# A change to a kernel

A Trainium2 kernel in raw Bass. Each change is traced through the code before it is run; then its result is given, and at the end why.

## The inputs

From the reference program:

~~~python
kernel_name = 'mk_lm_tower_d2_tok_ids256_r4_02d4af'
~~~

The reference program's inputs, by name, type and shape:

~~~text
x: int32 [8, 512]
itok_BS_0_23: int32 [8, 512]
itok_BS_0_11: int32 [8, 512]
itok_BS_0_30: int32 [8, 512]
L0_tok_hw: float32 [4, 3]
L0_tok_ph: float32 [4, 3]
L0_tok_W1: float32 [24, 128]
L0_tok_b1: float32 [128]
L0_tok_W2: float32 [128, 64]
L0_tok_b2: float32 [64]
L0_tok_gamma: float32 [64]
L0_tok_beta: float32 [64]
L0_tok_Wres: float32 [24, 64]
L0_tok_bres: float32 [64]
L0_ffn_Wq_pk: float32 [64, 512]
L0_ffn_pk_keys: float32 [2, 64, 8, 32]
L0_ffn_Wq: float32 [64, 512]
L0_ffn_keys_table: float32 [32768, 64]
L0_ffn_values_table: float32 [32768, 64]
L0_ffn_Wo: float32 [512, 64]
L1_attn_W_in: float32 [512, 64]
L1_attn_W_g: float32 [512, 512]
L1_attn_b_g: float32 [512]
L1_attn_W_xp_f: float32 [48, 128]
L1_attn_W_xp_b: float32 [48, 128]
L1_attn_W_dt_f: float32 [128, 16]
L1_attn_b_dt_f: float32 [128]
L1_attn_W_dt_b: float32 [128, 16]
L1_attn_b_dt_b: float32 [128]
L1_attn_A_log_f: float32 [128, 16]
L1_attn_A_log_b: float32 [128, 16]
L1_attn_D_f: float32 [128]
L1_attn_D_b: float32 [128]
L1_attn_W_out: float32 [64, 256]
L1_ffn_Wg: float32 [64, 8]
L1_ffn_bg: float32 [8]
L1_ffn_bias: float32 [8]
L1_ffn_W1: float32 [8, 64, 128]
L1_ffn_b1: float32 [8, 128]
L1_ffn_W2: float32 [8, 128, 64]
L1_ffn_b2: float32 [8, 64]
~~~

## The kernel

This version passes the check below. Parts that the changes do not touch are left out, as marked.

~~~python
from contextlib import ExitStack
import concourse.bass as bass
from concourse import mybir
ALU = mybir.AluOpType
ACT = mybir.ActivationFunctionType
AX = mybir.AxisListType
F32 = mybir.dt.float32
BF16 = mybir.dt.bfloat16
I32 = mybir.dt.int32
U32 = mybir.dt.uint32
P = 128
D = 64
B, S = 8, 512
TILES = B * S // P
TPB = S // P
EPS = 1e-5
HARM, NPER = 3, 4
FD = NPER * 2 * HARM
GROUPS = 4
GTOK = B * S // GROUPS
TWO_PI = 6.283185307179586
ROUND = 12582912.0
PI_A, PI_B, PI_C = 6.28125, 0.0019350051879882812, 3.019916050561733e-07
PI_MAX = 3.1415925
HEADS = 8
NKEY = 64
TOPK = 16
KDIM = 32
ROWS = 2 * HEADS
CAND = [TOPK // (a + 1) for a in range(TOPK)]
NCAND = sum(CAND)
WIDE = sum(1 for n in CAND if n > 1)
LOW = -3.0e38
SLOTS = 4
RING = 8
XRING = 4
FOLD = TOPK // 2
LOOKUP = 2
ROUTE_STEPS = 12
ROUTING_STEPS = 3 + TPB * ROUTE_STEPS
ATTEND_STEPS = HEADS + 5
GATES_STEPS, OUT_STEPS, EXPERTS_STEPS = 8, 2, 12
DI, NST, RANK = 128, 16, 16
DIRECTION_STEPS = NST + 6
CHUNK_STEPS = TILES // 2 + 4
CHUNK_AFTER = 6
CHUNKS_BETWEEN = (B - 2) // (TPB - 1)
FIRST_TOWER_STEPS = (B - 2) * CHUNK_STEPS + (TPB - 1) * ATTEND_STEPS
TOWER_STEPS = TPB * ATTEND_STEPS + GATES_STEPS + 2 * DIRECTION_STEPS + OUT_STEPS + EXPERTS_STEPS
ATANH = (2.0, 0.6666632294654846, 0.4002459645271301, 0.27965158224105835, 0.28157779574394226)
EXP, EDIM = 8, 128
def program(nc, A, out):
    ctx = ExitStack()
    with ctx:
        def sb(name, shape, dt=F32):
            return ctx.enter_context(nc.sbuf_tensor(name, shape, dt))
        def sem(name):
            return ctx.enter_context(nc.semaphore(name))
        bank = [ctx.enter_context(nc.psum_tensor(f"bank{i}", [P, 512], F32)) for i in range(8)]
        h = sb("h", [P, TILES, D])
        xT = sb("xT", [D, XRING * S])
        idf = sb("idf", [P, P])
        idb = sb("idb", [P, P], BF16)
        causal = sb("causal", [P, P], BF16)
        cand_no = sb("cand_no", [P, NCAND])
        head_base = sb("head_base", [P, HEADS, TOPK])
        exp_no = sb("exp_no", [P, EXP])
        ones = sb("ones", [1, P])
        spread3 = sb("spread3", [P, 2 * NST], BF16)
        w_feat = sb("w_feat", [P, 5 + 128 + D])
        tW1, tWres = w_feat[:, 5:5 + 128], w_feat[:, 5 + 128:]
        tW2 = sb("tW2", [128, D])
        tb1 = sb("tb1", [P, 1])
        trow = sb("trow", [P, 4, D])
        wqpk = sb("wqpk", [D, ROWS * KDIM])
        keys = sb("keys", [P, 4, 4 * NKEY])
        wq = sb("wq", [D, HEADS * D])
        wo = sb("wo", [P, 4, D])
        winT = sb("winT", [D, 4 * DI])
        wgT = sb("wgT", [P, 4, 4 * DI])
        bg_m = sb("bg_m", [P, 4])
        wxpT = sb("wxpT", [P, 2, P])
        wdtT = sb("wdtT", [RANK, 2, DI])
        bdt = sb("bdt", [P, 2])
        negA = sb("negA", [P, 2, NST])
        Dskip = sb("Dskip", [P, 2])
        woutT = sb("woutT", [P, 2, D])
        eWg = sb("eWg", [D, EXP])
        ebias = sb("ebias", [P, 2, EXP])
        eW1 = sb("eW1", [D, EXP, EDIM])
        eb1 = sb("eb1", [P, EXP])
        eW2 = sb("eW2", [P, EXP, D])
        eb2 = sb("eb2", [1, EXP * D])
        rows = sb("rows", [P, SLOTS, TOPK, 2 * D])
        ids_ring = sb("ids_ring", [P, RING, HEADS * TOPK], U32)
        ids_now = sb("ids_now", [P, 2, HEADS * TOPK], U32)
        w_ring = sb("w_ring", [P, RING, HEADS * TOPK])
        qpkT = sb("qpkT", [P, 4, P])
        sim = sb("sim", [P, ROWS, NKEY])
        best = sb("best", [P, ROWS, TOPK])
        besti = sb("besti", [P, ROWS, TOPK], U32)
# ... lines 102 to 105 left out
        fpos = sb("fpos", [P, HEADS, TOPK], U32)
        fposf = sb("fposf", [P, HEADS, TOPK])
        look = sb("look", [P, LOOKUP * TOPK * NCAND])
        assert LOOKUP * TOPK * NCAND >= ROWS * NKEY
# ... lines 110 to 131 left out
        dt = sb("dt", [P, S])
        dtu = sb("dtu", [P, S])
        mwork = sb("mwork", [P, 8, S])
        dA = mwork[:, 0:2, :]
        hC = mwork[:, 2:4, :]
        dBu = mwork[:, 4, :]
        hst = mwork[:, 5, :]
        bc_rest = mwork[:, 6, :]
        dt_low = mwork[0:RANK, 7, :]
        sp_relu, sp_u, sp_w, sp_l = (mwork[:, i, :] for i in (0, 1, 2, 3))
        hid = mwork
        def norm_set(tag):
            return dict(
                xc=sb(f"xc_{tag}", [P, TPB, D]), sq=sb(f"sq_{tag}", [P, TPB, D]),
                s=sb(f"s_{tag}", [P, TPB]), v=sb(f"v_{tag}", [P, TPB]), y0=sb(f"y0_{tag}", [P, TPB]),
                t=sb(f"t_{tag}", [P, TPB]), r=sb(f"r_{tag}", [P, TPB]), l=sb(f"l_{tag}", [P, TPB]))
        NR, NM = norm_set("r"), norm_set("m")
        xt4 = dtu[0:D, :]
        lg = sb("lg", [P, TPB, EXP])
        lmax = sb("lmax", [P, TPB, 8])
        lidx = sb("lidx", [P, TPB, 8], U32)
        lidf = sb("lidf", [P, TPB, 8])
        tw = sb("tw", [P, 4, TPB])
        comb = sb("comb", [P, 2, TPB, EXP])
        ymix = sb("ymix", [P, TPB, D])
        hout = sb("hout", [P, TPB, D])
        half = [P, TILES // 2, D]
        f1 = xzg[:, :, :].rearrange("p c s -> p (c s)")[:, 0:TILES * (D + 1)].rearrange("p (t d) -> p t d", d=D + 1)
        F1 = -(-TILES * (D + 1) // S)
        esc = xzg[:, F1:F1 + 2, :]
        fT = mwork[0:D, :, :].rearrange("p c s -> p (c s)")
        uT = dtu[0:D + 1, :]
        stats = val[:, 0, :, :, :].rearrange("p j a d -> p (j a d)")
        NE = []
        for i in range(2):
            NE.append({x: stats[:, 16 * (7 * i + k):16 * (7 * i + k) + 16] for k, x in
                       enumerate(("s", "v", "y0", "t", "r", "l", "r1"))})
            for k, x in enumerate(("xc", "sq")):
                NE[i][x] = kT[:, k, :, :].rearrange("p c s -> p (c s)").rearrange("p (t d) -> p t d", d=D)[
                    :, TILES // 2 * i:TILES // 2 * (i + 1), :]
        feat = xz[:, 0:2, :].rearrange("p a s -> p (a s)")
        idsb = xz[:, 2:4, :].rearrange("p a s -> p (a s)").bitcast(I32)
        ang = gate[:, 0:2, :].rearrange("p a s -> p (a s)")
        turn = gate[:, 2:4, :].rearrange("p a s -> p (a s)")
        h1 = mwork[:, 1:3, :]
        loaded = sem("loaded")
        ids_in, w_feat_in = sem("ids_in"), sem("w_feat_in")
        consts = sem("consts")
        weights_zeroed = sem("weights_zeroed")
        angle_done, feat_done, scaled_feat = sem("angle_done"), sem("feat_done"), sem("scaled_feat")
        h1_ps, h1_sb, h2_ps, h2_read = sem("h1_ps"), sem("h1_sb"), sem("h2_ps"), sem("h2_read")
        t_var, t_rstd = sem("t_var"), sem("t_rstd")
        u_var, u_rstd, u_sq, u_rl2 = sem("u_var"), sem("u_rstd"), sem("u_sq"), sem("u_rl2")
        f_done, fT_ps, fT_sb = sem("f_done"), sem("fT_ps"), sem("fT_sb")
        mixed = sem("mixed")
        score_ps, score_exp, mix_sb = sem("score_ps"), sem("score_exp"), sem("mix_sb")
        mixT_ps, mixT_read, m_sq, m_rl2 = sem("mixT_ps"), sem("mixT_read"), sem("m_sq"), sem("m_rl2")
        r_var, r_rstd, r_x, r_xT_ps, r_xT = (sem("r_" + x) for x in ("var", "rstd", "x", "xT_ps", "xT"))
        q_ps, q_sb, sim_ps, sim_sb = sem("q_ps"), sem("q_sb"), sem("sim_ps"), sem("sim_sb")
        picked, shifted, exped, ids_ready = sem("picked"), sem("shifted"), sem("exped"), sem("ids_ready")
        landed = [sem(f"landed{i}") for i in range(SLOTS)]
        weighted, summed, kv_sb, kT_ps, kT_sb = (sem(x) for x in ("weighted", "summed", "kv_sb", "kT_ps", "kT_sb"))
        aq_ps, aq_sb = sem("aq_ps"), sem("aq_sb")
        a_s, a_max, a_exp, a_T, a_Tsb, a_o, a_norm = (sem("a_" + x) for x in ("s", "max", "exp", "T", "Tsb", "o", "norm"))
        ao_T, ao_sb, ao_ps, ao_h = sem("ao_T"), sem("ao_sb"), sem("ao_ps"), sem("ao_h")
        m_var, m_rstd, m_x, m_xT_ps, m_xT = (sem("m_" + x) for x in ("var", "rstd", "x", "xT_ps", "xT"))
        xz_ps, xz_sb, mean_in, gsh_ps, gsh_in, sig_e, act_in = (
            sem(x) for x in ("xz_ps", "xz_sb", "mean_in", "gsh_ps", "gsh_in", "sig_e", "act_in"))
        xd_ps, xd_sb, dt_ps, sp_e, dt_in = (sem(x) for x in ("xd_ps", "xd_sb", "dt_ps", "sp_e", "dt_in"))
        bc_in = sem("bc_in")
        B_ps, C_ps, dA_in, dBu_in, scanned, hC_in, y_ps = (
            sem(x) for x in ("B_ps", "C_ps", "dA_in", "dBu_in", "scanned", "hC_in", "y_ps"))
        y_in, m_out_ps, m_done = sem("y_in"), sem("m_out_ps"), sem("m_done")
        e_var, e_rstd, e_x, e_xT_ps, e_xT = (sem("e_" + x) for x in ("var", "rstd", "x", "xT_ps", "xT"))
        lg_ps, lg_read, top_d, top_e, hid_ps, hid_sb, y2_ps, y2_read, e_done = (
            sem(x) for x in ("lg_ps", "lg_read", "top_d", "top_e", "hid_ps", "hid_sb", "y2_ps", "y2_read", "e_done"))
        stored = sem("stored")
        block = ctx.enter_context(nc.Block())
        def count(n):
            return max(n, 0) if isinstance(n, int) else n
        def t_is(b, j, t):
            return isinstance(b, int) and b * TPB + j == t
        def folds(b):
            return isinstance(b, int) and b == 0
        def idle(steps):
            for _ in range(steps):
                yield
        def schedule(eng, all_tokens, hand_over, sums, route_norm, route, attend, gates, direction, mix_out, experts):
            weigh, add_up, turn_kT = sums
            def routing(b):
                yield from route_norm(b)
                for j in range(TPB):
                    yield from route(b * TPB + j)
            def mamba_experts(b):
                yield from gates(b)
                for d in range(2):
                    yield from direction(b, d, (b + 1) * TPB)
                yield from mix_out(b)
                yield from experts(b)
            def tower(b):
                yield from attend(b - 1, TPB - 1, (ao_h, b * TPB - 1))
                yield from gates(b - 1)
                yield from direction(b - 1, 0, b * TPB)
                yield from attend(b, 0, (y_in, 2 * b - 1))
                yield from direction(b - 1, 1, b * TPB + 1)
                yield from mix_out(b - 1)
                yield from attend(b, 1, (m_done, b))
                yield from experts(b - 1)
                yield from attend(b, 2, (y2_read, b * TPB))
            def first_tower():
                q = 2
                for i in range(TPB - 1):
                    for _ in range(CHUNKS_BETWEEN):
                        yield from all_tokens(q, (ao_h, i))
                        q += 1
                    yield from attend(0, i, (mixT_read, q))
            def evenly(steps, units=TPB * HEADS):
                return [steps * (u + 1) // units - steps * u // units for u in range(units)]
            def weave(lines, u):
                for line, steps in lines:
                    for _ in range(steps[u]):
                        next(line)
            def batch(b, *lines):
                for u in range(TPB * HEADS):
                    j, hd = divmod(u, HEADS)
                    if u == 0 and not t_is(b, j, 0):
                        turn_kT(b - 1, TPB - 1, 3)
                    elif u > 0 and u % 2 == 0:
                        turn_kT(*((b, j, hd // 2 - 1) if hd > 0 else (b, j - 1, 3)))
                    weigh(b, j, hd)
                    weave(lines, u)
                    add_up(b, j, hd)
            def many(*stages):
                for stage in stages:
                    yield from stage
            for _ in all_tokens(0, (consts, 1)):
                pass
            beside = all_tokens(1, (consts, 1))
            lines = [(beside, evenly(CHUNK_STEPS - CHUNK_AFTER, ROUTE_STEPS + 3)),
                     (many(route_norm(0), route(0)), evenly(ROUTE_STEPS + 3, ROUTE_STEPS + 3))]
            for u in range(ROUTE_STEPS + 3):
                weave(lines, u)
            hand_over(0, 0)
            for _ in beside:
                pass
            batch(0, (first_tower(), evenly(FIRST_TOWER_STEPS)),
                  (many(*(route(t) for t in range(1, TPB)), routing(1)), evenly((TPB - 1) * ROUTE_STEPS + ROUTING_STEPS)))
            with eng.Fori(1, B - 1) as b:
                batch(b, (tower(b), evenly(TOWER_STEPS)), (routing(b + 1), evenly(ROUTING_STEPS)))
            behind = TOWER_STEPS - ATTEND_STEPS
            last = attend(B - 1, TPB - 1, (ao_h, B * TPB - 1))
            batch(B - 1, (tower(B - 1), evenly(behind, (TPB - 1) * HEADS) + [5, 5, ATTEND_STEPS - 10] + [0] * 5),
                  (last, [0] * (TPB - 1) * HEADS + [0, 0, 0, 3, 2, 0, 2, 0]))
            turn_kT(B - 1, TPB - 1, 3)
            for _ in many(last, mamba_experts(B - 1)):
                pass
        settled = {}
        def settle(eng):
            if eng not in settled:
                settled[eng] = sem(f"settled{len(settled)}")
            eng.sem_inc(settled[eng], 1)
        def bc(ap, shape, axis):
            return ap.unsqueeze(axis).broadcast_to(shape)
        n_loads = []
        @block.sync
        def _(sp):
            def load(dst, src):
                sp.dma_start(dst, src).then_inc(loaded, 16)
                n_loads.append(1)
            sp.sem_inc(stored, 16)
            sp.dma_start(idsb, A["ids_by_feature"]).then_inc(ids_in, 16)
            sp.dma_start(w_feat[:], A["feature_weights"]).then_inc(w_feat_in, 16)
            load(tW2[:], A["L0_tok_W2"])
            load(tb1[:], A["L0_tok_b1"].unsqueeze(1))
            for i, name in enumerate(("L0_tok_b2", "L0_tok_gamma", "L0_tok_beta", "L0_tok_bres")):
                load(trow[:, i, :], bc(A[name], [P, D], 0))
            load(wqpk[:], A["L0_ffn_Wq_pk"])
            load(wq[:], A["L0_ffn_Wq"])
            load(wo[:], A["L0_ffn_Wo"].rearrange("(c p) n -> p c n", p=P))
            load(winT[:], A["W_inT"])
            load(wgT[:], A["W_gT"].rearrange("(c p) n -> p c n", p=P))
            load(bg_m[:], A["b_gT"])
            sp.wait_ge(weights_zeroed, 1)
            for d, s in enumerate("fb"):
                load(wxpT[:, d, 0:RANK], A["W_xpT_" + s][:, 0:RANK])
                for i in range(1, 4):
                    load(wxpT[:, d, 2 * NST * i:2 * NST * (i + 1)], A["W_xpT_" + s][:, RANK:RANK + 2 * NST])
                load(wdtT[:, d, :], A["W_dtT_" + s])
                load(bdt[:, d:d + 1], A["L1_attn_b_dt_" + s].unsqueeze(1))
                load(negA[:, d, :], A["L1_attn_A_log_" + s])
                load(Dskip[:, d:d + 1], A["L1_attn_D_" + s].unsqueeze(1))
            load(woutT[:], A["W_outT"].rearrange("(c p) n -> p c n", p=P))
            load(eWg[:], A["L1_ffn_Wg"])
            load(ebias[:, 0, :], bc(A["L1_ffn_bg"], [P, EXP], 0))
            load(ebias[:, 1, :], bc(A["L1_ffn_bias"], [P, EXP], 0))
            load(eW1[:], A["L1_ffn_W1"].rearrange("e d f -> d e f"))
            load(eb1[:], A["eb1T"])
            load(eW2[:], A["L1_ffn_W2"].rearrange("e f d -> f e d"))
            load(eb2[:], A["L1_ffn_b2"].rearrange("e d -> (e d)").unsqueeze(0))
            for g in range(4):
                load(keys[32 * g:32 * g + 32, :, NKEY * g:NKEY * g + NKEY],
                     A["keysT"].rearrange("(c g) d k -> g d c k", g=4)[g])
            out_v = out.rearrange("b s d -> (b s) d").rearrange("(t p) d -> p t d", p=P)
            with sp.Fori(0, B) as b:
                sp.wait_ge(e_done, b + 1)
                sp.dma_start(out_v[:, bass.ds(b * TPB, TPB), :], hout[:]).then_inc(stored, 16)
                sp.wait_ge(stored, 16 * b + 32)
                settle(sp)
        LOADS = len(n_loads)
        @block.gpsimd
        def _(pool):
            pool.memset(idf[:], 0.0)
            pool.memset(idb[:], 0.0)
            pool.memset(causal[:], 0.0)
# ... lines 346 to 356 left out
            pool.iota(cand_no[:], pattern=[[1, NCAND]], base=0, channel_multiplier=0,
                      allow_small_or_imprecise_dtypes=True)
            pool.iota(exp_no[:], pattern=[[1, EXP]], base=0, channel_multiplier=0,
                      allow_small_or_imprecise_dtypes=True)
            pool.iota(head_base[:], pattern=[[NKEY * NKEY, HEADS], [0, TOPK]], base=0, channel_multiplier=0,
                      allow_small_or_imprecise_dtypes=True).then_inc(consts, 1)
            with pool.Fori(0, TILES // 2) as t2:
                for u in range(2):
                    t = t2 * 2 + u
                    pool.wait_ge(ids_ready, t + 1)
                    for hd in range(HEADS):
                        pool.wait_ge(summed, t * HEADS + hd + 1)
                        settle(pool)
                        for k in range(TOPK):
                            c = hd * TOPK + k
# ... lines 372 to 376 left out
        def _(pe):
            mm = pe.matmul
            pe.wait_ge(consts, 1)
            def hidden(n):
                c, g = divmod(n, GROUPS)
                r = slice(32 * g, 32 * g + FD)
                pe.wait_ge(h1_sb, max(n - 1, 0))
                mm(bank[n % 2][:, :], tW1[r, :], feat[r, c * S:c * S + S], start=True, stop=True).then_inc(h1_ps, 1)
            pe.wait_ge(scaled_feat, 1)
            hidden(0)
            pe.wait_ge(loaded, 16 * LOADS)
            for n in range(2 * GROUPS):
# ... lines 389 to 394 left out
                for j in range(TPB):
                    ps = bank[2 + n % 2]
                    mm(ps[:, D * j:D * j + D], h1[:, n % 2, P * j:P * j + P], tW2[:], start=True, stop=True)
                    last = mm(ps[:, 256 + D * j:256 + D * j + D], feat[r, c * S + P * j:c * S + P * j + P], tWres[r, :],
                              start=True, stop=True)
                last.then_inc(h2_ps, 1)
            for q in range(B):
# ... lines 402 to 406 left out
            def all_tokens(q, free):
                n = q * TILES
                def scores(j):
                    pe.wait_ge(score_exp, max(n + j - 1, 0))
                    mm(bank[4 + j % 2][:, :], fT[:, P * j:P * j + P], fT[:, q * S:q * S + S],
                       start=True, stop=True).then_inc(score_ps, 1)
                pe.wait_ge(free[0], free[1])
                pe.wait_ge(fT_sb, B)
                scores(0)
                yield
                for j in range(TILES):
                    if j + 1 < TILES:
                        scores(j + 1)
                    pe.wait_ge(score_exp, n + j + 1)
                    mm(bank[7][0:D + 1, :], f1[:, j, :], esc[:, j % 2, :], start=(j == 0),
                       stop=(j == TILES - 1)).then_inc(mixed, 1)
                    if j % 2 == 1:
                        yield
                yield
                pe.wait_ge(mix_sb, q + 1)
                pe.wait_ge(mixT_read, q)
                for j in range(TPB):
                    last = pe.transpose(bank[6][:, (D + 1) * j:(D + 1) * (j + 1)], uT[:, P * j:P * j + P],
                                        idf[0:D + 1, 0:D + 1])
                last.then_inc(mixT_ps, 1)
                yield
                yield
            def turn_kT(b, j, c):
                p = (b * TPB + j) * 4 + c
                pe.wait_ge(kv_sb, 2 * p + 2)
                pe.transpose(bank[3][:, 0:P], k_now[:, P * c:P * c + P], idf[:]).then_inc(kT_ps, 1)
            def weigh(b, j, hd):
                pass
            def add_up(b, j, hd):
                m = (b * TPB + j) * HEADS + hd
                pe.wait_ge(weighted, m + 1)
                pe.wait_ge(kv_sb, count(m - 1))
                if hd % 2 == 1:
                    pe.wait_ge(kT_sb, count((b * TPB + j) * 4 + hd // 2))
                n = FOLD if folds(b) else TOPK
                for k in range(n):
                    last = mm(bank[3 * (hd % 2)][:, 0:2 * D], idf[:], rows[:, hd % SLOTS, k, :],
                              start=(k == 0), stop=(k == n - 1))
                last.then_inc(summed, 1)
            def route_norm(b):
                yield from idle(2)
                pe.wait_ge(r_x, b + 1)
                pe.wait_ge(sim_sb, b * TPB)
                settle(pe)
                for j in range(TPB):
                    last = pe.transpose(bank[1][0:D, P * j:P * j + P], NR["sq"][:, j, :], idf[:])
                last.then_inc(r_xT_ps, 1)
                yield
            def route(t):
                pe.wait_ge(r_xT, t // TPB + 1)
                pe.wait_ge(sim_sb, t)
                settle(pe)
                for c in range(4):
                    last = mm(bank[1][:, P * c:P * c + P], wqpk[:, P * c:P * c + P],
                              xT[:, bass.ds((t % (XRING * TPB)) * P, P)], start=True, stop=True)
                last.then_inc(q_ps, 1)
                yield
                pe.wait_ge(q_sb, t + 1)
                for c in range(4):
                    last = mm(bank[1 + c // 2][:, 256 * (c % 2):256 * (c % 2) + 256], qpkT[:, c, :], keys[:, c, :],
                              start=True, stop=True)
                last.then_inc(sim_ps, 1)
                yield from idle(ROUTE_STEPS - 1)
            def attend(b, i, free):
                par = b % 2
                t = b * TPB + i
                g = t * HEADS
                def scores(u):
                    pe.wait_ge(a_exp, count(g + u - 1))
                    if u % 2 == 0:
                        pe.wait_ge(kT_sb, 4 * t + u // 2 + 1)
                    ps = bank[4 + u % 2]
                    mm(ps[:, 0:P * (i + 1)], qz[:, u, :], kT[:, par, u // 2, 0:P * (i + 1)], start=True, stop=False)
                    mm(ps[:, P * i:P * i + P], idb[:], causal[:], start=False, stop=True).then_inc(a_s, 1)
                def turn_probs(u):
                    pe.wait_ge(a_exp, g + u + 1)
                    pe.wait_ge(a_Tsb, g + u)
                    for j in range(i + 1):
                        last = pe.transpose(bank[6][:, P * j:P * j + P], prob[:, u % 2, P * j:P * j + P], idf[:])
                    last.then_inc(a_T, 1)
                def mix_values(u):
                    pe.wait_ge(a_Tsb, g + u + 1)
                    pe.wait_ge(a_norm, g + u)
                    for j in range(i + 1):
                        last = mm(bank[7][:, 0:D], probT[:, u % 2, j, :], val[:, par, j, u, :],
                                  start=(j == 0), stop=(j == i))
                    last.then_inc(a_o, 1)
                pe.wait_ge(free[0], free[1])
                settle(pe)
                for c in range(4):
                    last = mm(bank[6][:, P * c:P * c + P], wq[:, P * c:P * c + P],
                              xT[:, bass.ds((t % (XRING * TPB)) * P, P)], start=True, stop=True)
                last.then_inc(aq_ps, 1)
                yield
                pe.wait_ge(aq_sb, t + 1)
                scores(0)
                yield
                for u in range(HEADS):
                    if u + 1 < HEADS:
                        scores(u + 1)
                    turn_probs(u)
                    if u > 0:
                        mix_values(u - 1)
                    yield
                mix_values(HEADS - 1)
                yield
                pe.wait_ge(a_norm, g + HEADS)
                for c in range(4):
                    last = pe.transpose(bank[6][:, P * c:P * c + P], o_now[:, P * c:P * c + P], idf[:])
                last.then_inc(ao_T, 1)
                yield
                pe.wait_ge(ao_sb, t + 1)
                for c in range(4):
                    last = mm(bank[7][:, 0:D], oT[:, c, :], wo[:, c, :], start=(c == 0), stop=(c == 3))
                last.then_inc(ao_ps, 1)
                yield
            def gates(b):
                yield from idle(2)
                pe.wait_ge(m_x, b + 1)
                settle(pe)
                for j in range(TPB):
                    last = pe.transpose(bank[4][0:D, P * j:P * j + P], NM["sq"][:, j, :], idf[:])
                last.then_inc(m_xT_ps, 1)
                yield
                pe.wait_ge(m_xT, b + 1)
                for c in range(4):
                    mm(bank[4 + (c + 1) % 4][:, :], winT[:, P * c:P * c + P], xt4, start=True,
                       stop=True).then_inc(xz_ps, 1)
                yield
                pe.wait_ge(mean_in, b + 1)
                for m in range(4):
                    for k in range(4):
                        last = mm(bank[5][:, m:m + 1], wgT[:, k, P * m:P * m + P], xmean[:, k:k + 1],
                                  start=(k == 0), stop=(k == 3))
                last.then_inc(gsh_ps, 1)
                yield from idle(GATES_STEPS - 4)
            def direction(b, d, tiles):
                m = b * 2 + d
                n0 = m * NST
                def spread_B(n):
                    if n >= 2:
                        pe.wait_ge(dBu_in, n0 + n - 1)
                    mm(bank[4 + 2 * (n % 2)][:, :], spread3[:, n:n + 1].broadcast_to([P, P]), bc3[:],
                       start=True, stop=True).then_inc(B_ps, 1)
                def spread_C(n):
                    if n >= 1:
                        pe.wait_ge(hC_in, n0 + n)
                    mm(bank[5][:, :], spread3[:, NST + n:NST + n + 1].broadcast_to([P, P]), bc3[:],
                       start=True, stop=True).then_inc(C_ps, 1)
                def add_y(n):
                    pe.wait_ge(hC_in, n0 + n + 1)
                    mm(bank[7][:, :], idf[:], hC[:, n % 2, :], start=(n == 0), stop=(n == NST - 1)).then_inc(y_ps, 1)
                pe.wait_ge(act_in, b + 1)
                mm(bank[6][:, :], wxpT[:, d, :], xz[:, 2 * d, :], start=True, stop=True).then_inc(xd_ps, 1)
                yield
                pe.wait_ge(ao_h, tiles)
                if d == 1:
                    pe.wait_ge(y_in, m)
                pe.wait_ge(xd_sb, m + 1)
                mm(bank[7][:, :], wdtT[:, d, :], dt_low, start=True, stop=True).then_inc(dt_ps, 1)
                yield
                yield
# ... lines 574 to 586 left out
            def mix_out(b):
                pe.wait_ge(y_in, 2 * b + 2)
                for j in range(TPB):
                    for d in range(2):
                        last = mm(bank[6][:, D * j:D * j + D], gate[:, 2 * d, P * j:P * j + P], woutT[:, d, :],
                                  start=(d == 0), stop=(d == 1))
                last.then_inc(m_out_ps, 1)
                yield from idle(OUT_STEPS)
            def experts(b):
                yield from idle(2)
                pe.wait_ge(e_x, b + 1)
                settle(pe)
                for j in range(TPB):
                    last = pe.transpose(bank[4][0:D, P * j:P * j + P], NM["sq"][:, j, :], idf[:])
# ... lines 601 to 603 left out
                for j in range(TPB):
                    last = mm(bank[5][:, EXP * j:EXP * j + EXP], xt4[:, P * j:P * j + P], eWg[:], start=True, stop=True)
                last.then_inc(lg_ps, 1)
                for e in range(EXP):
                    if e >= 2:
                        pe.wait_ge(hid_sb, EXP * b + e - 1)
                    mm(bank[6 + e % 2][:, :], eW1[:, e, :], xt4, start=True, stop=True).then_inc(hid_ps, 1)
                    if e % 2 == 1:
                        yield
                pe.wait_ge(lg_read, b + 1)
                pe.wait_ge(hid_sb, EXP * b + EXP)
                for j in range(TPB):
                    ps = bank[4 + j % 2]
                    if j >= 2:
                        pe.wait_ge(y2_read, TPB * b + j - 1)
                    mm(ps[:, :], ones[:], eb2[:], start=True, stop=False)
                    for e in range(EXP):
                        last = mm(ps[:, D * e:D * e + D], hid[:, e, P * j:P * j + P], eW2[:, e, :],
                                  start=False, stop=(e == EXP - 1))
                    last.then_inc(y2_ps, 1)
                    yield
                yield
            schedule(pe, all_tokens, lambda t, parity: None, (weigh, add_up, turn_kT), route_norm, route, attend, gates, direction, mix_out, experts)
        @block.scalar
        def _(act):
            ac = act.activation
            act.wait_ge(consts, 1)
            def rstd(N, done_v, done_r, n, scale=1.0):
                act.wait_ge(done_v, n + 1)
                ac(N["l"][:], N["v"][:], ACT.Ln, scale=scale)
                act.drain()
                ac(N["y0"][:], N["l"][:], ACT.Exp, scale=-0.5).then_inc(done_r, 1)
# ... lines 636 to 642 left out
            def relu(n):
                act.wait_ge(h1_ps, n + 1)
                act.wait_ge(h2_ps, max(n - 1, 0))
                ac(h1[:, n % 2, :], bank[n % 2][:, :], ACT.Relu, bias=tb1[:, 0:1]).then_inc(h1_sb, 1)
# ... lines 647 to 660 left out
            def all_tokens(q, free):
                n = q * TILES
                def expo(j):
                    act.wait_ge(score_ps, n + j + 1)
                    act.wait_ge(mixed, max(n + j - 1, 0))
                    ac(esc[:, j % 2, :], bank[4 + j % 2][:, :], ACT.Exp).then_inc(score_exp, 1)
                expo(0)
                yield
                for j in range(TILES):
                    if j + 1 < TILES:
                        expo(j + 1)
                    if j % 2 == 1:
                        yield
                act.wait_ge(mixed, n + TILES)
                act.wait_ge(mixT_ps, q)
                ac(uT, bank[7][0:D + 1, :], ACT.Copy).then_inc(mix_sb, 1)
                yield
                rstd(NM, m_sq, m_rl2, q, scale=2.0 ** 40)
                yield
                yield
            def turn_kT(b, j, c):
                p = (b * TPB + j) * 4 + c
                act.wait_ge(kT_ps, p + 1)
                ac(kT[:, b % 2, c, P * j:P * j + P], bank[3][:, 0:P], ACT.Copy).then_inc(kT_sb, 1)
            def weigh(b, j, hd):
                pass
            def add_up(b, j, hd):
                m = (b * TPB + j) * HEADS + hd
                ps = bank[3 * (hd % 2)]
                act.wait_ge(summed, SLOTS + m + 1)
                ac(k_now[:, D * hd:D * hd + D], ps[:, 0:D], ACT.Copy)
                ac(val[:, b % 2, j, hd, :], ps[:, D:2 * D], ACT.Copy).then_inc(kv_sb, 1)
            def route_norm(b):
                rstd(NR, r_var, r_rstd, b)
                yield from idle(2)
                act.wait_ge(r_xT_ps, b + 1)
                ac(xT[:, bass.ds((b % XRING) * S, S)], bank[1][0:D, :], ACT.Copy).then_inc(r_xT, 1)
                yield
            def route(t):
                act.wait_ge(q_ps, t + 1)
                ac(qpkT[:, :, :].rearrange("p c t -> p (c t)"), bank[1][:, :], ACT.Copy).then_inc(q_sb, 1)
                yield
                act.wait_ge(sim_ps, t + 1)
                act.wait_ge(picked, t)
                for i in range(2):
                    last = ac(sim[:, 8 * i:8 * i + 8, :].rearrange("p r k -> p (r k)"), bank[1 + i][:, :], ACT.Copy)
                last.then_inc(sim_sb, 1)
                yield from idle(5)
                act.wait_ge(shifted, t + 1)
                ac(shift[:], shift[:], ACT.Exp).then_inc(exped, 1)
                yield from idle(6)
            def attend(b, i, free):
                t = b * TPB + i
                g = t * HEADS
                def expo(u):
                    w = P * (i + 1)
                    act.wait_ge(a_max, g + u + 1)
                    ac(prob[:, u % 2, 0:w], bank[4 + u % 2][:, 0:w], ACT.Exp, bias=negmax[:, u % 2:u % 2 + 1],
                       accum_out=psum_row[:, u % 4:u % 4 + 1]).then_inc(a_exp, 1)
                act.wait_ge(aq_ps, t + 1)
                for half in range(2):
                    r = slice(D * half, D * half + D)
                    last = ac(qz[r, half::2, :], bank[6][r, :].rearrange("p (c t) -> p c t", t=P), ACT.Copy,
                              scale=D ** -0.5)
                last.then_inc(aq_sb, 1)
                yield
                expo(0)
                yield
                for u in range(HEADS):
                    if u + 1 < HEADS:
                        expo(u + 1)
                    act.wait_ge(a_T, g + u + 1)
                    act.wait_ge(a_o, count(g + u - 1))
                    ac(probT[:, u % 2, 0:i + 1, :], bank[6][:, 0:P * (i + 1)].rearrange("p (c t) -> p c t", t=P),
                       ACT.Copy).then_inc(a_Tsb, 1)
                    yield
                yield
                act.wait_ge(ao_T, t + 1)
                ac(oT[:], bank[6][:, :].rearrange("p (c t) -> p c t", t=P), ACT.Copy).then_inc(ao_sb, 1)
                yield
                yield
            def gates(b):
                rstd(NM, m_var, m_rstd, b)
                yield from idle(2)
                act.wait_ge(m_xT_ps, b + 1)
                ac(xt4, bank[4][0:D, :], ACT.Copy).then_inc(m_xT, 1)
                yield
                for c in range(4):
                    act.wait_ge(xz_ps, 4 * b + c + 1)
                    ac(xz[:, c, :], bank[4 + (c + 1) % 4][:, :], ACT.Copy, accum_out=xsum[:, c:c + 1]).then_inc(xz_sb, 1)
                yield from idle(2)
                act.wait_ge(gsh_in, b + 1)
                for c in range(4):
                    last = ac(gate[:, c, :], xz[:, c, :], ACT.Exp, bias=ngsh[:, c:c + 1], scale=-1.0)
                last.then_inc(sig_e, 1)
                yield from idle(3)
            def direction(b, d, tiles):
                m = b * 2 + d
                n0 = m * NST
                def decay(n):
                    if n >= 2:
                        act.wait_ge(scanned, n0 + n - 1)
                    ac(dA[:, n % 2, :], dt[:], ACT.Exp, scale=negA[:, d, n:n + 1]).then_inc(dA_in, 1)
# ... lines 764 to 781 left out
            def mix_out(b):
                yield from idle(OUT_STEPS)
            def experts(b):
# ... lines 785 to 798 left out
                yield from idle(5)
            schedule(act, all_tokens, lambda t, parity: None, (weigh, add_up, turn_kT), route_norm, route, attend, gates, direction, mix_out, experts)
        @block.vector
        def _(dve):
            tt, ts, stt = dve.tensor_tensor, dve.tensor_scalar, dve.scalar_tensor_tensor
            def seq(*ops):
                for i, op in enumerate(ops):
                    last = op()
                    if i + 1 < len(ops):
                        dve.drain()
                return last
            def newton(N, v):
                return (lambda: tt(N["t"][:], N["y0"][:], N["y0"][:], ALU.mult),
                        lambda: tt(N["t"][:], N["t"][:], v, ALU.mult),
                        lambda: ts(N["t"][:], N["t"][:], -0.5, 1.5, ALU.mult, ALU.add),
                        lambda: tt(N["r"][:], N["t"][:], N["y0"][:], ALU.mult))
            def centre(N, src, done_v):
                shape = [P, N["s"].shape[1], D]
                seq(lambda: dve.tensor_reduce(N["s"][:], src, AX.X, ALU.add),
                    lambda: stt(out=N["xc"][:], in0=bc(N["s"][:], shape, 2), scalar=-1.0 / D, in1=src,
                                op0=ALU.mult, op1=ALU.add),
                    lambda: tt(N["sq"][:], N["xc"][:], N["xc"][:], ALU.mult),
                    lambda: dve.tensor_reduce(N["s"][:], N["sq"][:], AX.X, ALU.add),
                    lambda: ts(N["v"][:], N["s"][:], 1.0 / D, EPS, ALU.mult, ALU.add).then_inc(done_v, 1))
            def scaled(N, done_r, n):
                dve.wait_ge(done_r, n + 1)
                shape = [P, N["s"].shape[1], D]
                return seq(*newton(N, N["v"][:]),
                           lambda: tt(N["sq"][:], N["xc"][:], bc(N["r"][:], shape, 2), ALU.mult))
# ... lines 828 to 847 left out
            def embed(n):
                dve.wait_ge(h2_ps, n + 1)
                ps = bank[2 + n % 2]
                to = slice(TPB * (n % GROUPS), TPB * (n % GROUPS) + TPB)
                tt(NE[n // GROUPS]["sq"][:, to, :], ps[:, 0:256].rearrange("p (j d) -> p j d", d=D), row[0], ALU.add)
                tt(h[:, TPB * n:TPB * n + TPB, :], ps[:, 256:512].rearrange("p (j d) -> p j d", d=D), row[3],
                   ALU.add).then_inc(h2_read, 1)
                dve.drain()
            def unit_vectors(i):
                N = NE[i]
# ... lines 858 to 867 left out
                yield
                centre(N, h[:, here, :], u_var)
                yield
                dve.wait_ge(u_rstd, i + 1)
                seq(*newton(N, N["v"]),
                    lambda: tt(N["r1"], N["r"], N["r"], ALU.mult),
                    lambda: tt(N["v"], N["r1"], N["s"], ALU.mult),
                    lambda: ts(N["v"], N["v"], 1e-24, None, ALU.max).then_inc(u_sq, 1),
                    lambda: dve.tensor_copy(N["r1"], N["r"]))
                yield
                dve.wait_ge(u_rl2, i + 1)
                seq(lambda: ts(N["y0"], N["y0"], 2.0 ** 20, None, ALU.mult),
                    *newton(N, N["v"]),
                    lambda: tt(N["r"], N["r"], N["r1"], ALU.mult))
                dve.drain()
                yield
            for n in range(GROUPS):
                embed(n)
            first, second = unit_vectors(0), unit_vectors(1)
            next(first)
            for n in range(GROUPS, 2 * GROUPS):
                embed(n)
                next(first)
            for _ in second:
                pass
            dve.memset(f1[:, :, D:D + 1], 1.0)
            for i in range(2):
                tt(f1[:, TILES // 2 * i:TILES // 2 * (i + 1), 0:D], NE[i]["xc"], bc(NE[i]["r"], half, 2),
                   ALU.mult).then_inc(f_done, 1)
            dve.drain()
            tt(spread3[:], idb[:, 32:64], idb[:, 64:96], ALU.add)
            dve.drain()
            tt(spread3[:], spread3[:], idb[:, 96:128], ALU.add)
            dve.drain()
            def all_tokens(q, free):
                tile4 = slice(q * TPB, q * TPB + TPB)
                yield from idle(CHUNK_STEPS - 2)
                dve.wait_ge(mixT_ps, q + 1)
                mixT = bank[6][:, 0:TPB * (D + 1)].rearrange("p (j d) -> p j d", d=D + 1)
                seq(lambda: dve.reciprocal(tw[:, 0, :].unsqueeze(2), mixT[:, :, D:D + 1]),
                    lambda: ts(tw[:, 0, :], tw[:, 0, :], 1.0 - 0.8, None, ALU.mult),
                    lambda: tt(NM["xc"][:], mixT[:, :, 0:D], bc(tw[:, 0, :], [P, TPB, D], 2),
                               ALU.mult).then_inc(mixT_read, 1),
                    lambda: stt(out=NM["xc"][:], in0=f1[:, tile4, 0:D], scalar=0.8, in1=NM["xc"][:],
                                op0=ALU.mult, op1=ALU.add),
                    lambda: tt(NM["sq"][:], NM["xc"][:], NM["xc"][:], ALU.mult),
                    lambda: dve.tensor_reduce(NM["s"][:], NM["sq"][:], AX.X, ALU.add),
                    lambda: ts(NM["v"][:], NM["s"][:], 1e-24, None, ALU.max).then_inc(m_sq, 1))
                yield
                dve.wait_ge(m_rl2, q + 1)
                seq(lambda: ts(NM["y0"][:], NM["y0"][:], 2.0 ** 20, None, ALU.mult),
                    *newton(NM, NM["v"][:]),
                    lambda: tt(NM["xc"][:], NM["xc"][:], bc(NM["r"][:], [P, TPB, D], 2), ALU.mult),
                    lambda: tt(h[:, tile4, :], h[:, tile4, :], NM["xc"][:], ALU.add))
                dve.drain()
                yield
            def turn_kT(b, j, c):
                pass
            def add_up(b, j, hd):
                pass
            def hand_over(t, parity):
                dve.tensor_copy(ids_now[:, parity, :], ids_ring[:, t % RING, :]).then_inc(ids_ready, 1)
            def weigh(b, j, hd):
                t = b * TPB + j
                slot = hd % SLOTS
                if hd == (5 if t_is(b, j, 0) else 3) and not t_is(b, j, TILES - 1):
                    hand_over(t + 1, (j + 1) % 2)
                dve.wait_ge(landed[slot], 16 * TOPK * (t * (HEADS // SLOTS) + hd // SLOTS + 1))
                last = tt(rows[:, slot, :, :], rows[:, slot, :, :],
                          bc(w_ring[:, t % RING, TOPK * hd:TOPK * hd + TOPK], [P, TOPK, 2 * D], 2), ALU.mult)
                if folds(b):
                    dve.drain()
                    last = tt(rows[:, slot, 0:FOLD, :], rows[:, slot, 0:FOLD, :], rows[:, slot, FOLD:TOPK, :], ALU.add)
                last.then_inc(weighted, 1)
            def route_norm(b):
                dve.wait_ge(r_xT_ps, b)
                centre(NR, h[:, bass.ds(b * TPB, TPB), :], r_var)
                yield
                scaled(NR, r_rstd, b).then_inc(r_x, 1)
                yield
                yield
            def route(t):
                ring = t % RING
                yield from idle(2)
                dve.wait_ge(sim_sb, t + 1)
                settle(dve)
                rr = range(ROWS)
                for r in rr:
                    dve.max(best[:, r, 0:8], sim[:, r, :])
                dve.drain()
                yield
                for r in rr:
                    dve.match_replace(sim2[:, r, :], best[:, r, 0:8], sim[:, r, :], LOW)
                    last = dve.max_index(besti[:, r, 0:8], best[:, r, 0:8], sim[:, r, :])
                last.then_inc(picked, 1)
                dve.drain()
                yield
                for r in rr:
                    dve.max(best[:, r, 8:16], sim2[:, r, :])
                dve.drain()
                for r in rr:
                    dve.max_index(besti[:, r, 8:16], best[:, r, 8:16], sim2[:, r, :])
                dve.drain()
                tt(bestf[:, 0:HEADS, :], besti[:, 0:HEADS, :], head_base[:], ALU.add)
                ts(bestf[:, HEADS:ROWS, :], besti[:, HEADS:ROWS, :], float(NKEY), None, ALU.mult)
                dve.drain()
                yield
                for src, dst in ((best, cval), (bestf, cid)):
                    at = 0
                    for a in range(WIDE):
                        n = CAND[a]
                        tt(dst[:, :, at:at + n], src[:, 0:HEADS, a:a + 1].broadcast_to([P, HEADS, n]),
                           src[:, HEADS:ROWS, 0:n], ALU.add)
                        at += n
                    n = TOPK - WIDE
                    tt(dst[:, :, at:at + n], src[:, 0:HEADS, WIDE:TOPK],
                       src[:, HEADS:ROWS, 0:1].broadcast_to([P, HEADS, n]), ALU.add)
                dve.drain()
                hh = range(HEADS)
                for r in hh:
                    dve.max(fval[:, r, 0:8], cval[:, r, :])
                dve.drain()
                yield
                for r in hh:
                    dve.match_replace(cval2[:, r, :], fval[:, r, 0:8], cval[:, r, :], LOW)
                    dve.max_index(fpos[:, r, 0:8], fval[:, r, 0:8], cval[:, r, :])
                dve.drain()
                for r in hh:
                    dve.max(fval[:, r, 8:16], cval2[:, r, :])
                dve.drain()
                for r in hh:
                    dve.max_index(fpos[:, r, 8:16], fval[:, r, 8:16], cval2[:, r, :])
                tt(shift[:], fval[:], fval[:, :, 0:1].broadcast_to([P, HEADS, TOPK]),
                   ALU.subtract).then_inc(shifted, 1)
                dve.drain()
                dve.tensor_copy(fposf[:], fpos[:])
                dve.drain()
                yield
                for q in range(HEADS // LOOKUP):
                    hs = slice(LOOKUP * q, LOOKUP * q + LOOKUP)
                    full = [P, LOOKUP, TOPK, NCAND]
                    lk = look[:, :].rearrange("p (a k c) -> p a k c", a=LOOKUP, k=TOPK)
                    lk2 = look[:, :].rearrange("p (r c) -> p r c", c=NCAND)
                    two = [P, LOOKUP * TOPK, NCAND]
                    tt(lk2, bc(fposf[:, hs, :].rearrange("p a k -> p (a k)"), two, 2), bc(cand_no[:], two, 1),
                       ALU.is_equal)
                    dve.drain()
                    tt(lk, lk, bc(cid[:, hs, :], full, 2), ALU.mult)
                    dve.drain()
                    dve.tensor_reduce(fposf[:, hs, :].rearrange("p a k -> p (a k)"), lk2, AX.X, ALU.add)
                    dve.drain()
                    yield
                dve.tensor_copy(ids_ring[:, ring, :], fposf[:, :, :].rearrange("p a k -> p (a k)"))
                dve.wait_ge(exped, t + 1)
                seq(lambda: dve.tensor_reduce(fsum[:], shift[:], AX.X, ALU.add),
                    lambda: dve.reciprocal(fsum[:], fsum[:]),
                    lambda: tt(w_ring[:, ring, :].rearrange("p (a k) -> p a k", k=TOPK), shift[:],
                               bc(fsum[:], [P, HEADS, TOPK], 2), ALU.mult))
                dve.drain()
                yield
            def attend(b, i, free):
                t = b * TPB + i
                g = t * HEADS
                def row_max(u):
                    dve.wait_ge(a_s, g + u + 1)
                    dve.tensor_reduce(negmax[:, u % 2:u % 2 + 1], bank[4 + u % 2][:, 0:P * (i + 1)], AX.X, ALU.max,
                                      negate=True).then_inc(a_max, 1)
                def normalise(u):
                    dve.wait_ge(a_o, g + u + 1)
                    dve.reciprocal(rrow[:], psum_row[:, u % 4:u % 4 + 1])
                    dve.drain()
                    ts(o_now[:, D * u:D * u + D], bank[7][:, 0:D], rrow[:, 0:1], None, ALU.mult).then_inc(a_norm, 1)
                    dve.drain()
                yield
                row_max(0)
                yield
                for u in range(HEADS):
                    if u >= 2:
                        normalise(u - 2)
                    if u + 1 < HEADS:
                        row_max(u + 1)
                    yield
                normalise(HEADS - 2)
                normalise(HEADS - 1)
                yield
                yield
                dve.wait_ge(ao_ps, t + 1)
                hi = h[:, t, :]
                tt(hi, hi, bank[7][:, 0:D], ALU.add).then_inc(ao_h, 1)
                dve.drain()
                yield
            def gates(b):
                tile4 = bass.ds(b * TPB, TPB)
                centre(NM, h[:, tile4, :], m_var)
                yield
                scaled(NM, m_rstd, b).then_inc(m_x, 1)
                yield from idle(3)
                dve.wait_ge(xz_sb, 4 * b + 4)
                ts(xmean[:], xsum[:], 1.0 / S, None, ALU.mult).then_inc(mean_in, 1)
                yield
                dve.wait_ge(gsh_ps, b + 1)
                seq(lambda: tt(gsh[:], bank[5][:, 0:4], bg_m[:], ALU.add),
                    lambda: ts(ngsh[:], gsh[:], -1.0, None, ALU.mult).then_inc(gsh_in, 1))
                yield
                dve.wait_ge(sig_e, b + 1)
                g2 = gate[:, :, :].rearrange("p c s -> p (c s)")
                seq(lambda: ts(g2, g2, 1.0, None, ALU.add),
                    lambda: dve.reciprocal(g2, g2))
                dve.drain()
                yield
                for c in (0, 2, 1, 3):
                    last = stt(out=xz[:, c, :], in0=xz[:, c, :], scalar=gsh[:, c:c + 1], in1=gate[:, c, :],
                               op0=ALU.add, op1=ALU.mult)
                last.then_inc(act_in, 1)
                dve.drain()
                yield
            def direction(b, d, tiles):
                m = b * 2 + d
                n0 = m * NST
# ... lines 1087 to 1138 left out
            def experts(b):
# ... lines 1140 to 1190 left out
                yield
            schedule(dve, all_tokens, hand_over, (weigh, add_up, turn_kT), route_norm, route, attend, gates, direction, mix_out, experts)
def kernel(**inputs):
    import numpy as np
# ... lines 1195 to 1224 left out
    arrays = {k: np.ascontiguousarray(v) for k, v in arrays.items()}
    nc = bacc.Bacc("TRN2", target_bir_lowering=False, num_devices=1)
    A = {k: nc.dram_tensor("in_" + k, v.shape, mybir.dt.from_np(v.dtype), kind="ExternalInput").ap()
         for k, v in arrays.items()}
    out = nc.dram_tensor("out", (B, S, D), F32, kind="ExternalOutput").ap()
# ... lines 1230 to 1233 left out
~~~

## The check

Each version is built for the chip and then run in the instruction-level simulator with its race detector on. The run must end, and the outputs must be finite and agree with the reference within bounds. A version can fail by a data race, a semaphore race, a deadlock, NaN or inf, wrong values, a read of memory that it has not written, or a refusal by the build. The simulator fills memory that was never written with NaN and refuses most reads of bytes that still belong to an earlier tile.

## Change 1, to the kernel above

~~~diff
--- before.py
+++ after.py
@@ -37,7 +37,8 @@
 FOLD = TOPK // 2
 LOOKUP = 2
 ROUTE_STEPS = 12
-ROUTING_STEPS = 3 + TPB * ROUTE_STEPS
+NORM_STEPS = 3
+AHEAD = 2
 ATTEND_STEPS = HEADS + 5
 GATES_STEPS, OUT_STEPS, EXPERTS_STEPS = 8, 2, 12
 DI, NST, RANK = 128, 16, 16
@@ -218,10 +219,13 @@
                 yield
         def schedule(eng, all_tokens, hand_over, sums, route_norm, route, attend, gates, direction, mix_out, experts):
             weigh, add_up, turn_kT = sums
-            def routing(b):
-                yield from route_norm(b)
-                for j in range(TPB):
+            def routing(b, tiles, more=True):
+                for j in tiles:
                     yield from route(b * TPB + j)
+                if more:
+                    yield from route_norm(b + 1)
+                    for j in range(AHEAD):
+                        yield from route((b + 1) * TPB + j)
             def mamba_experts(b):
                 yield from gates(b)
                 for d in range(2):
@@ -267,20 +271,22 @@
             for _ in all_tokens(0, (consts, 1)):
                 pass
             beside = all_tokens(1, (consts, 1))
-            lines = [(beside, evenly(CHUNK_STEPS - CHUNK_AFTER, ROUTE_STEPS + 3)),
-                     (many(route_norm(0), route(0)), evenly(ROUTE_STEPS + 3, ROUTE_STEPS + 3))]
-            for u in range(ROUTE_STEPS + 3):
+            lines = [(beside, evenly(CHUNK_STEPS - CHUNK_AFTER, ROUTE_STEPS + NORM_STEPS)),
+                     (many(route_norm(0), route(0)), evenly(ROUTE_STEPS + 3, ROUTE_STEPS + NORM_STEPS))]
+            for u in range(ROUTE_STEPS + NORM_STEPS):
                 weave(lines, u)
             hand_over(0, 0)
             for _ in beside:
                 pass
             batch(0, (first_tower(), evenly(FIRST_TOWER_STEPS)),
-                  (many(*(route(t) for t in range(1, TPB)), routing(1)), evenly((TPB - 1) * ROUTE_STEPS + ROUTING_STEPS)))
+                  (routing(0, range(1, TPB)), evenly((TPB - 1 + AHEAD) * ROUTE_STEPS + NORM_STEPS)))
             with eng.Fori(1, B - 1) as b:
-                batch(b, (tower(b), evenly(TOWER_STEPS)), (routing(b + 1), evenly(ROUTING_STEPS)))
+                batch(b, (tower(b), evenly(TOWER_STEPS)), (routing(b, range(AHEAD, TPB)), evenly(TPB * ROUTE_STEPS + NORM_STEPS)))
             behind = TOWER_STEPS - ATTEND_STEPS
             last = attend(B - 1, TPB - 1, (ao_h, B * TPB - 1))
             batch(B - 1, (tower(B - 1), evenly(behind, (TPB - 1) * HEADS) + [5, 5, ATTEND_STEPS - 10] + [0] * 5),
+                  (routing(B - 1, range(AHEAD, TPB), more=False),
+                   evenly((TPB - AHEAD) * ROUTE_STEPS, (TPB - 1) * HEADS) + [0] * HEADS),
                   (last, [0] * (TPB - 1) * HEADS + [0, 0, 0, 3, 2, 0, 2, 0]))
             turn_kT(B - 1, TPB - 1, 3)
             for _ in many(last, mamba_experts(B - 1)):
~~~

### Trace

1. Hunks in order.
 - Constants: `ROUTING_STEPS` (51) goes; `NORM_STEPS = 3` and `AHEAD = 2` arrive.
 - `routing`: now routes the given tiles of b, then, if `more`, `route_norm(b + 1)` and tiles 0 and 1 of b+1. It touches `xT`, `NR`, bank 1 and bank 2, `sim`, `ids_ring`, `w_ring`, and semaphores `r_*`, `q_*`, `sim_*`, `picked`, `shifted`, `exped`.
 - Prologue: literals renamed around `ROUTE_STEPS`.
 - Batch 0: the second line is `routing(0, range(1, TPB))`, spread over 32 units.
 - Fori body: `routing(b, range(AHEAD, TPB))`, spread over 32 units.
 - Last batch: gains a routing line with `more=False`, spread over 24 units plus eight zeros.

2. Constants and prologue. `ROUTE_STEPS + NORM_STEPS` = 15, the same as `ROUTE_STEPS + 3`, so the prologue still runs `route_norm(0)` (3 yields) and `route(0)` (12 yields). No printed line still names `ROUTING_STEPS` after the diff; `TOWER_STEPS` and `FIRST_TOWER_STEPS` do not use it. This hunk closes.

3. Do generator lengths match the step counts? `route` on the vector engine yields 2 (idle), then after the first max, `picked`, `bestf`, the first `fval` half and `fposf` (5), then 4 lookups, then 1: 12. On PE it is 1 + 11; on scalar 1 + 5 + 6. `route_norm` yields 3 on each.
 - Batch 0: 3·12 + 3 + 2·12 = 63, and (3 + 2)·12 + 3 = 63.
 - Body: 24 + 3 + 24 = 51, and 4·12 + 3 = 51.
 - Last: 24 and 24.
 No `next` runs past an end, and no tile is skipped: tiles 0..5 by the end of batch 0, four more per trip for b = 1..6 up to 29, then 30 and 31.

4. Counting semaphores. Tiles are still routed in the order 0, 1, 2, ..., so `sim_sb >= t`, `picked >= t`, `q_sb >= t + 1` keep meeting the same increments. `pe.wait_ge(r_xT, t // TPB + 1)` for t = 4b+2 asks for b+1, which `route_norm(b)` reached in the earlier batch. `route_norm(b+1)` on PE waits `pe.wait_ge(sim_sb, b * TPB)` with its argument b+1, thus 4(b+1); tiles up to 4b+3 were routed just before it. Bank 1 is then free, since scalar has copied it out. No cycle arises here.

5. `xT` ring of four batches. In trip b, `route_norm(b+1)` writes slot (b+1)%4, while `attend` reads batches b−1 and b, and `route` reads b and b+1. For b = 3 that is slot 0 written, slots 2 and 3 read. The three batches in use have distinct slots among four; the slot overwritten belongs to batch b−3. For `w_ring`, tile t+8 overwrites tile t; routing is now at most about six tiles ahead, so this distance shrinks rather than grows.

6. The producer of ids. `hand_over(t, parity)` runs `dve.tensor_copy(ids_now[:, parity, :], ids_ring[:, t % RING, :]).then_inc(ids_ready, 1)` with no semaphore wait for the route: it relies on vector program order, so `route(t)` must have written `ids_ring` earlier in the stream. The write is `dve.tensor_copy(ids_ring[:, ring, :], ...)`, after the fourth lookup's yield, the eleventh; so it is emitted by the twelfth `next`. Question: does each `hand_over` still come after that twelfth step?
 Inside `batch`, the order per unit is `weigh`, then `weave(lines, u)`, so before unit u's `weigh` a line of S steps over 32 units has made S·u//32 steps.

7. Body trips, S = 51. `hand_over(t + 1, ...)` falls at hd = 3.
 - u = 3: tile 4b+1, routed in the previous batch.
 - u = 11: tile 4b+2 needs 12; 51·11//32 = 17.
 - u = 19: tile 4b+3 needs 24; 51·19//32 = 30.
 - u = 27: tile 4(b+1) needs 24 + 3 + 12 = 39; 51·27//32 = 43.
 All four are met. The weights of tile 4b+2 at u = 16 are met as well.

8. Batch 0, S = 63. For t = 0 the condition `hd == (5 if t_is(b, j, 0) else 3)` hands over tile 1 at u = 5. The routing line begins with `route(1)`, which needs 12 steps. Steps made before unit 5: 63·5//32 = 315//32 = 9. The write to `ids_ring[:, 1, :]` needs the twelfth step. At 63 steps, u = 6 gives 11 and u = 7 gives 13, so tile 1's ids are first written in the weave of unit 6.
 Check against the old version: S = 3·12 + 51 = 87, and 87·5//32 = 13, so the write preceded the copy there. The special hd = 5 fitted the old pace.
 Thus the copy at unit 5 reads ring slot 1 before any `route` has written it. `route(0)` wrote slot 0 only, and `ids_ring` is its own `sb` allocation, not a view. Left-out lines 346 to 356 and 110 to 131 could in principle hold another writer; no printed line initialises `ids_ring`.

9. What follows from it. `ids_now[:, 1, :]` takes never-written words. The copy is uint32, so the NaN fill becomes very large row numbers; `ids_ready` is incremented and gpsimd then uses those ids for the gather of tile 1 (the gather lines 372 to 376 are left out). Either the read of unwritten bytes is refused at once, or the gather index leaves the table. Both are the same kind of failure. The later write by `route(1)` is on the same engine after the copy and repairs nothing, since the copy happens once.

10. Remaining batch 0 hand-overs: u = 11, tile 2 needs 24; 63·11//32 = 21, again too early, slot 2 unwritten. u = 19, tile 3 needs 36; 63·19//32 = 37, met. u = 27, tile 4 needs 36 + 3 + 12 = 51; 63·27//32 = 53, met.

11. Last batch, 24 steps over 24 units, one per unit. Tile 30 is handed over at u = 11 after 11 steps, needing 12; tile 31 at u = 19 after 19 steps, needing 24. Slots 6 and 7 then still hold tiles 22 and 23, so rows for the wrong tokens would be gathered: finite but wrong values, reached only much later. The weights are in time (16 ≥ 12 at u = 16, 24 ≥ 24 at u = 24).

12. Could something earlier stop the run? The new calls use the same instructions with symbolic t of the same form, so no new operand appears for the build. No wait of units 0 to 5 lacks its increment (step 4). The copy of unit 5 therefore issues.

13. Weighing: the early `hand_over(1)` in batch 0 is certain on every schedule, because program order on one queue fixes it, and it comes before the stale ids of the last batch. The forecast is a read of never-written `ids_ring` words, or the out-of-bounds gather they cause; NaN on the way or wrong values are the lesser alternatives.

Verdict before the run: it reads memory that it has not written, or goes out of bounds (chance of passing: 3 in 100).

### Result

The version read memory that it had not written, or went out of bounds.

~~~text
RuntimeError: Attempt to read data for sbuf tensor ids_ring (id: 40) accessed memory that's uninitialized
~~~

## Trying a fix

Steps 8, 10 and 11 found it. `ids_ring` in the message is the source of `hand_over`: 9 steps precede unit 5 and 21 precede unit 11, where tiles 1 and 2 need 12 and 24. The last batch is also short, 11 against 12 and 19 against 24; both lines need a front-loaded pace.

~~~diff
--- before.py
+++ after.py
@@ -280,5 +280,7 @@
                 pass
             batch(0, (first_tower(), evenly(FIRST_TOWER_STEPS)),
-                  (routing(0, range(1, TPB)), evenly((TPB - 1 + AHEAD) * ROUTE_STEPS + NORM_STEPS)))
+                  (routing(0, range(1, TPB)),
+                   evenly((TPB - 1) * ROUTE_STEPS, ROUTE_STEPS)
+                   + evenly(AHEAD * ROUTE_STEPS + NORM_STEPS, TPB * HEADS - ROUTE_STEPS)))
             with eng.Fori(1, B - 1) as b:
                 batch(b, (tower(b), evenly(TOWER_STEPS)), (routing(b, range(AHEAD, TPB)), evenly(TPB * ROUTE_STEPS + NORM_STEPS)))
@@ -287,5 +289,5 @@
             batch(B - 1, (tower(B - 1), evenly(behind, (TPB - 1) * HEADS) + [5, 5, ATTEND_STEPS - 10] + [0] * 5),
                   (routing(B - 1, range(AHEAD, TPB), more=False),
-                   evenly((TPB - AHEAD) * ROUTE_STEPS, (TPB - 1) * HEADS) + [0] * HEADS),
+                   evenly((TPB - AHEAD) * ROUTE_STEPS, (TPB - AHEAD) * HEADS) + [0] * (AHEAD * HEADS)),
                   (last, [0] * (TPB - 1) * HEADS + [0, 0, 0, 3, 2, 0, 2, 0]))
             turn_kT(B - 1, TPB - 1, 3)
~~~

Batch 0 now makes 15, 33, 45 and 56 steps before units 5, 11, 19 and 27, against needs of 12, 24, 36 and 51. The last batch makes 16 and 24 before units 11 and 19, against 12 and 24. Totals stay 63 and 24, over 32 entries each. Route order, buffers and waits are unchanged. The remaining risk is routing beside the last tower, which the original never ran, should a left-out line share storage; a pass is expected. Chance of passing: 88 in 100.

The patched version passed the check.

The pass confirms that the front-loaded `evenly` lists cure the refused read; no run was on a chip. The patch adds no wait and gives up only the even spread of routing over batch 0 and the last batch. The last batch's hunk was never tested alone. The forecast's worry that routing beside the last tower might share left-out storage was a guess, and nothing failed there. `hand_over` still relies on pacing.

## Why change 1 failed

A copy that has no wait covering its producer, directly or through another engine, is right only if the producer was emitted earlier on the same queue. The rule comes from the code: `weave` fixes the order in which the generators emit. Before the change a line of 87 steps made 87·5//32 = 13 by unit 5, one more than `route(1)` needs. A chip would be harmed: the code gives tile 1 ids that nothing computed.

The trace in hindsight. The forecast before the first run was right, and by the real cause; step 8 decided it. Step 5 overstates the lead in "at most about six tiles ahead": under change 1 routing works at most two tiles past the one in use, for instance on 4b+5 while 4b+3 is in use, and formerly four; its conclusion that the distance shrinks stands. In the patched batch 0 the lead is briefly three, in units 14, 15 and 23, well within `RING`. The result settles step 9's doubt: the read itself was refused. Step 8 left lines 346 to 356 and 110 to 131 open as possible writers; the message shows that the words were uninitialized. The early hand-overs of step 10's tile 2 and of step 11 were not reached by the failing run; the patched pacing removes both.

To carry over. When a change alters how many steps a generator makes per unit, recompute for each fixed consumer point, in the first and last batches too, whether the producing step has already been emitted. A consumer guarded by program order alone has no wait to catch it.
